# A change to a kernel

A Trainium2 kernel in raw Bass for eight cores. Each change is traced through the code before it is run; then its result is given, and at the end why.

## The inputs

From the reference program:

~~~python
kernel_name = 'mk_prb_d1_jaxref_1024_c130fe'
def setup_inputs(seed: int = 0):
    np.random.seed(seed)
    _w = jnp.asarray
    def _L0_attn_setup():
        import jax, jax.numpy as jnp
        import numpy as np
        import math
        DIM = 1024
        THETA = 10000.0
        def rope_cos_sin(seq_len, dim, dtype=jnp.float32):
            inv = 1.0 / THETA ** (jnp.arange(0, dim, 2, dtype=jnp.float32) / dim)
            t = jnp.arange(seq_len, dtype=jnp.float32)
            ang = jnp.outer(t, inv)
            return (jnp.cos(ang).astype(dtype), jnp.sin(ang).astype(dtype))
        def apply_rotary(x, cos, sin):
            B, S, D = x.shape
            xr = x[..., 0::2]
            xi = x[..., 1::2]
            or_ = xr * cos - xi * sin
            oi_ = xr * sin + xi * cos
            return jnp.stack([or_, oi_], axis=-1).reshape(B, S, D)
        key = jax.random.key(seed)
        ks = jax.random.split(key, 5)
        B, S, D = (4, 2048, DIM)
        x = jax.random.normal(ks[0], (B, S, D), dtype=jnp.float32)
        s = 1.0 / math.sqrt(D)
        wq = jax.random.normal(ks[1], (D, D), dtype=jnp.float32) * s
        wk = jax.random.normal(ks[2], (D, D), dtype=jnp.float32) * s
        wv = jax.random.normal(ks[3], (D, D), dtype=jnp.float32) * s
        wo = jax.random.normal(ks[4], (D, D), dtype=jnp.float32) * s
        return {'x': x, 'wq': wq, 'wk': wk, 'wv': wv, 'wo': wo}
    _L0_attn_in = _L0_attn_setup()
    def _L0_ffn_setup():
        import jax, jax.numpy as jnp
        import numpy as np
        HIDDEN = 1024
        N_ROUTED = 16
        N_SHARED = 2
        TOP_K = 2
        MID_R = HIDDEN // 4
        MID_S = HIDDEN // 2
        key = jax.random.key(seed)
        ks = jax.random.split(key, 8)
        s = 0.02
        return {'x': jax.random.normal(ks[0], (2, 1024, HIDDEN), dtype=jnp.float32), 'router_w': jax.random.normal(ks[1], (HIDDEN, N_ROUTED), dtype=jnp.float32) * s, 'wg_r': jax.random.normal(ks[2], (N_ROUTED, HIDDEN, MID_R), dtype=jnp.float32) * s, 'wu_r': jax.random.normal(ks[3], (N_ROUTED, HIDDEN, MID_R), dtype=jnp.float32) * s, 'wd_r': jax.random.normal(ks[4], (N_ROUTED, MID_R, HIDDEN), dtype=jnp.float32) * s, 'wg_s': jax.random.normal(ks[5], (N_SHARED, HIDDEN, MID_S), dtype=jnp.float32) * s, 'wu_s': jax.random.normal(ks[6], (N_SHARED, HIDDEN, MID_S), dtype=jnp.float32) * s, 'wd_s': jax.random.normal(ks[7], (N_SHARED, MID_S, HIDDEN), dtype=jnp.float32) * s}
    _L0_ffn_in = _L0_ffn_setup()
    _d = {
        "L0_attn_x": _L0_attn_in["x"],
        "L0_attn_wq": _L0_attn_in["wq"],
        "L0_attn_wk": _L0_attn_in["wk"],
        "L0_attn_wv": _L0_attn_in["wv"],
        "L0_attn_wo": _L0_attn_in["wo"],
        "L0_ffn_router_w": _L0_ffn_in["router_w"],
        "L0_ffn_wg_r": _L0_ffn_in["wg_r"],
        "L0_ffn_wu_r": _L0_ffn_in["wu_r"],
        "L0_ffn_wd_r": _L0_ffn_in["wd_r"],
        "L0_ffn_wg_s": _L0_ffn_in["wg_s"],
        "L0_ffn_wu_s": _L0_ffn_in["wu_s"],
        "L0_ffn_wd_s": _L0_ffn_in["wd_s"],
    }
    _x0 = _d["L0_attn_x"]
    _d["L0_attn_x"] = jax.random.normal(jax.random.fold_in(jax.random.key(seed), 1), (8, 4096, 1024), dtype=_x0.dtype)
    del _x0
    return _d
~~~

## The kernel

This version passes the check below. Parts that the changes do not touch are left out, as marked.

~~~python
import math
from contextlib import ExitStack
import numpy as np
import ml_dtypes
import concourse.bass as bass
import concourse.mybir as mybir
from concourse.bass_utils import run_bass_kernel_spmd
F32 = mybir.dt.float32
BF16 = mybir.dt.bfloat16
I32 = mybir.dt.int32
AF = mybir.ActivationFunctionType
ALU = mybir.AluOpType
AX = mybir.AxisListType
BFNP = ml_dtypes.bfloat16
S = 4096
D = 1024
NCH = 8
NE = 16
MID_R = 256
NTT = S // 512
NTOK = S // 128
NRT = 2 * S // 128 + NE - 1
SCALE = 1.0 / 32.0
EPS_LN = 1e-5
EPS_RT = 1e-9
C_ZERO, C_NHALF, C_DESC, C_ROW, C_K, C_T, C_TOK, C_P = 0, 1, 2, 18, 34, 66, 145, 177
NCST = 178
XV, REG, KEEP, END = 16512, 90240, 223360, 229344
class Chain:
    def __init__(self, eng, sem):
        self.eng, self.sem, self.n = eng, sem, 0
    def step(self, inst):
        inst.then_inc(self.sem, 1)
        self.n += 1
    def hold(self):
        self.eng.wait_ge(self.sem, self.n)
def first_plan():
    p = [("N", 0), ("N", 1), ("T", 0), ("N", 2), ("T", 1), ("N", 3), ("T", 2), ("N", 4), ("T", 3),
# ... lines 39 to 65 left out
def build():
    nc = bass.Bass("TRN2", target_bir_lowering=False)
    root = ExitStack()
    def din(name, shape, dt):
        return nc.dram_tensor(name, shape, dt, kind="ExternalInput").ap()
    def dscr(name, shape, dt):
        return nc.dram_tensor(name, shape, dt).ap()
# ... lines 73 to 87 left out
    out_d = nc.dram_tensor("out", [S + 128, D], F32, kind="ExternalOutput").ap()
# ... lines 89 to 91 left out
    def sem(stack, name):
        return stack.enter_context(nc.semaphore(name))
    def sems(stack, name, n):
        return [sem(stack, "%s%d" % (name, i)) for i in range(n)]
    slab = root.enter_context(nc.sbuf_tensor("slab", [128, END - XV], mybir.dt.uint8))
    class Area:
        def __init__(self, at, end):
            self.at, self.end = at, end
        def take(self, name, cols, dt):
            size = -(-cols * (2 if dt == BF16 else 4) // 32) * 32
            t = nc.alloc_sbuf_tensor_at(name, [128, cols], dt, offset=self.at)
            self.at += size
            assert self.at <= self.end, (name, self.at, self.end)
            return t
    keep = Area(KEEP, END)
    sqr = keep.take("squaresS", 3 * 128, BF16)
    ident, ltri, ones = sqr[:, 0:128], sqr[:, 128:256], sqr[:, 256:384]
# ... lines 109 to 116 left out
    small = keep.take("smallS", 64, F32)
    nc.const_aps.register(F32, 0.0, cst[:, C_ZERO:C_ZERO + 1])
    xv = nc.alloc_sbuf_tensor_at("xvS", [128, 9 * 4096], BF16, offset=XV)
    pall = root.enter_context(nc.psum_tensor("pall", [128, 4096], F32))
    def bank(b):
        return pall[:, b * 512:(b + 1) * 512]
    def bank16(b):
        return bank(b).bitcast(BF16)
    def xnt(tt, c):
        o = (tt + 1) * 4096 + c * 512
        return xv[:, o:o + 512]
    def run_block(tensor, vector, scalar, sync, gpsimd):
        with nc.Block() as block:
            block.tensor(tensor)
            block.vector(vector)
            block.scalar(scalar)
            block.sync(sync)
            block.gpsimd(gpsimd)
    wa_at, wb_at, wvo_at = REG + 65536, REG + 81920, REG + 98304
    stage_at, base_at = REG + 114688, REG + 126976
    def sb_at(name, cols, dt, at):
        return nc.alloc_sbuf_tensor_at(name, [128, cols], dt, offset=at)
# ... lines 139 to 141 left out
    def phase_s():
# ... lines 143 to 156 left out
        def xb(g):
            return g if g < 8 else 8 + g % 3
        def xrb(g):
            return g if g < 8 else 8 + g % 2
# ... lines 161 to 273 left out
        def scalar(act):
            act.wait_ge(s_c, 32)
            act.activation(small[:, 60:61], cst[:, C_ZERO:C_ZERO + 1], AF.Tanh)
            for p in plan:
# ... lines 278 to 286 left out
                elif p[0] == "T":
# ... lines 288 to 291 left out
                    act.copy(xv[:, o:o + 4096].rearrange("p (c t) -> p c t", c=NCH)[
                        :, :, (g % 4) * 128:(g % 4) * 128 + 128],
                        bank16(b).rearrange("p (c t) -> p c t", c=NCH)).then_inc(s_tev, 1)
                elif p[0] == "GU":
                    q = gu_no[p[1:]]
# ... lines 297 to 301 left out
                elif p[0] == "DN":
                    for h in range(2):
                        d = 8 * p[1] + 2 * p[2] + h
                        act.wait_ge(s_dn, d + 1)
                        if d >= 3:
                            act.wait_ge(s_st[d % 3], 16 * (d // 3))
                        act.copy(dst[d % 3][:, :], bank(6 + h)).then_inc(s_dne, 1)
                elif p[0] == "RT" and p[1] == 3:
                    act.wait_ge(s_lm, 1)
                    act.activation(t1[:, :], t1[:, :], AF.Exp)
                    act.activation(v32[3][:, :], v32[3][:, :], AF.Exp).then_inc(s_ex, 1)
        def vector(dve):
            own = Chain(dve, s_own)
            def do(inst):
                own.step(inst)
                own.hold()
            def over_t(v):
                return v.rearrange("p (t o) -> p t o", o=1).to_broadcast([128, NTOK, NE])
            def over_e(v):
                return v.rearrange("p (o e) -> p o e", o=1).to_broadcast([128, NTOK, NE])
            def te(a):
                return a[:, :].rearrange("p (t e) -> p t e", e=NE)
            desc = cst[:, C_DESC:C_DESC + NE]
            tok1 = cst[:, C_TOK:C_TOK + NTOK]
            def best(src, one, m):
                do(dve.reduce_max(m, te(src), AX.X))
                do(dve.tensor_tensor(te(t1), te(src), over_t(m), ALU.is_ge))
                do(dve.tensor_tensor(te(t1), te(t1), over_e(desc), ALU.mult))
                do(dve.reduce_max(v32[2][:, :], te(t1), AX.X))
                do(dve.tensor_tensor(te(one), te(t1), over_t(v32[2][:, :]), ALU.is_equal))
            def route(k):
                own.hold()
                if k == 0:
                    dve.wait_ge(s_norm, NTOK)
                    dve.wait_ge(s_tp, NTOK)
                    dve.wait_ge(s_xst[8], 16 * 12)
                    dve.wait_ge(s_xst[9], 16 * 12)
# ... lines 339 to 402 left out
                else:
                    tb = tabl[:, :].rearrange("p (t c) -> p t c", c=2)
                    do(dve.memset(tabl[:, :], 0))
                    dve.tensor_copy(tb[:, :, 0], cst[:, C_ROW:C_ROW + 1].to_broadcast([128, NRT])
                                    ).then_inc(s_pads, 1)
            sb_et = rs.take("s_et", NRT, F32)
            same = rs.take("s_same", NRT, F32)
            for p in plan:
                if p[0] == "N":
                    g = p[1]
                    s, xx = stat[g % 3], xs[xb(g)]
                    dve.wait_ge(s_x[xb(g)], 16 * (1 if g < 8 else (g - 8) // 3 + 1))
                    if g >= 3:
                        dve.wait_ge(s_norm, g - 2)
                    own.hold()
                    own.step(dve.bn_stats(s[:, 0:6], xx[:, 0:512]))
                    own.step(dve.bn_stats(s[:, 6:12], xx[:, 512:1024]))
                    own.hold()
                    own.step(dve.bn_aggr(s[:, 12:14], s[:, 0:12].rearrange("p (a b) -> p a b", a=2)))
                    own.hold()
                    own.step(dve.tensor_scalar(s[:, 14:15], s[:, 13:14], EPS_LN, None, ALU.add))
                    dve.tensor_scalar(s[:, 15:16], s[:, 12:13], -1.0, None, ALU.mult).then_inc(s_stat, 1)
                elif p[0] == "R":
                    g, n = p[1], b1_no[p]
                    dve.wait_ge(s_b1, n + 1)
                    dve.tensor_copy(lg[:, g * NE:g * NE + NE], bank(1)[:, 0:NE]).then_inc(s_b1e, 1)
                elif p[0] == "F":
                    k, n = p[1], b1_no[p]
                    dve.wait_ge(s_b1, n + 1)
                    dve.tensor_copy(wvo[:, (k // 2) * D + (k % 2) * 512:(k // 2) * D + (k % 2) * 512 + 512],
                                    bank(1)).then_inc(s_b1e, 1)
                elif p[0] == "GU":
                    tt, m = p[1:]
                    q = gu_no[p[1:]]
                    b = 2 + 2 * (q % 2)
                    dve.wait_ge(s_th, q + 1)
                    own.step(dve.scalar_tensor_tensor(th[q % 2][:, :], th[q % 2][:, :], 1.0, bank(b),
                                                      ALU.add, ALU.mult))
                    if tt >= 2 and m == 0:
                        dve.wait_ge(s_dn, 8 * (tt - 1))
                    dve.wait_ge(s_u, q + 1)
                    own.hold()
                    dve.scalar_tensor_tensor(hs[tt % 2][:, m * 512:m * 512 + 512], th[q % 2][:, :], 0.5,
                                             bank(b + 1), ALU.mult, ALU.mult).then_inc(s_h, 1)
                elif p[0] == "RT":
                    if p[1] == 0:
                        dve.wait_ge(s_b1e, NB1)
                    route(p[1])
        def gpsimd(gp):
            pn = 0
            def shared(m):
                gp.dma_start(wg[:, m * 1024:(m + 1) * 1024], wgs_d[m]).then_inc(s_w[m], 16)
                gp.dma_start(wu[:, m * 1024:(m + 1) * 1024], wus_d[m]).then_inc(s_w[m], 16)
            shared(0)
            gp.dma_start(rw[:, :], rw_d).then_inc(s_c2, 16)
            for p in plan:
                if p[0] == "N":
# ... lines 460 to 467 left out
                    gp.wait_ge(s_pown, pn)
                    gp.tensor_tensor(s[:, 17:18], s[:, 15:16], s[:, 16:17], ALU.mult).then_inc(s_pow, 1)
                    if g in (1, 3, 5):
                        shared((g + 1) // 2)
                elif p[0] == "GU":
                    tt, m = p[1:]
                    q = gu_no[p[1:]]
                    if tt == 0 and m + 4 < NCH:
                        if q:
                            gp.wait_ge(s_g, q)
                        shared(m + 4)
                    elif tt == 1 and m < 4:
                        gp.wait_ge(s_g, q)
                        for k in range(2 * m, 2 * m + 2):
                            gp.dma_start(wd[:, k * 1024:(k + 1) * 1024], wds_d[k]).then_inc(s_wd, 16)
                    elif tt in (2, 3):
                        gp.wait_ge(s_g, q)
                        if q == gu_no[2, 0]:
                            gp.wait_ge(s_tp, 8)
                            for i in range(8):
                                gp.wait_ge(s_xst[i], 16)
                        to, of, done = (wv, wv_d, s_wv) if tt == 2 else (wo, wo_d, s_wo)
                        gp.dma_start(to[:, m * D:(m + 1) * D], of[:, m * D:(m + 1) * D]).then_inc(done, 16)
                    elif tt in (6, 7):
                        gp.wait_ge(s_g, q)
                        if q == gu_no[6, 0]:
                            gp.wait_ge(s_b1, b1_no["F", 15] + 1)
                        to, of = (wk, wk_d) if tt == 6 else (wq, wq_d)
                        gp.dma_start(to[:, m * D:(m + 1) * D], of[:, m * D:(m + 1) * D]).then_inc(s_kq, 16)
            gp.dma_start(xn_d[S:S + 128, :], zero_d).then_inc(s_zero, 16)
# ... lines 498 to 503 left out
        def sync(sp):
            def load(g):
                sp.dma_start(xs[xb(g)][:, :], x_d[g * 128:g * 128 + 128, :]).then_inc(s_x[xb(g)], 16)
# ... lines 507 to 511 left out
            for p in plan:
                if p[0] == "N":
                    g = p[1]
                    sp.wait_ge(s_norm, g + 1)
                    if 8 <= g + 3 < NTOK:
                        load(g + 3)
                    sp.dma_start(xn_d[g * 128:g * 128 + 128, :], xr[xrb(g)][:, :]
                                 ).then_inc(s_xst[xrb(g)], 16)
                elif p[0] == "DN":
                    tt, j = p[1:]
                    for h in range(2):
# ... lines 523 to 534 left out
        st.close()
    kall = sb_at("kallS", NTT * 4096, BF16, REG)
    q_first = sb_at("q_first", NCH * 128, BF16, lg_at)
    s_q = sems(root, "ql", 2)
    def phase_pa():
        tab = [sb_at("p_tab%d" % i, 1536, F32, stage_at + 6144 * i) for i in range(2)]
        rot = sb_at("p_rot", 1024, F32, base_at)
        qst = sb_at("p_qst", 1024, BF16, base_at + 4096)
        s_tab, s_qst = sems(root, "p_tab", 2), sem(root, "p_qst")
        s_pair, s_rope, s_v, s_ve = sem(root, "p_pair"), sem(root, "p_rope"), sem(root, "p_v"), sem(root, "p_ve")
        s_own, s_slot, s_back = sem(root, "p_own"), sem(root, "p_slot"), sem(root, "p_back")
        NI = NTT * 4
        pairs = ((0, 1), (2, 3), (6, 7))
        def values(pe, i):
            tt, c = i // 4, i % 4
            for h in range(2):
                v = 2 * i + h
                if v >= 2:
                    pe.wait_ge(s_ve, v - 1)
                for d in range(NCH):
                    mm = pe.matmul(bank(4 + h), xnt(tt, d)[:, c * 128:c * 128 + 128],
                                   wvo[:, d * D + h * 512:d * D + h * 512 + 512],
                                   start=(d == 0), stop=(d == NCH - 1))
                mm.then_inc(s_v, 1)
        def tensor_p(pe):
            for i in range(NI):
                tt, c = i // 4, i % 4
                for kind, w in enumerate((wk, wq)):
# ... lines 563 to 571 left out
                if i >= 1:
                    values(pe, i - 1)
            values(pe, NI - 1)
        def scalar_p(act):
            for i in range(NI):
                for h in range(2):
                    act.wait_ge(s_v, 2 * i + h + 1)
                    act.copy(xv[:, i * 1024 + h * 512:i * 1024 + h * 512 + 512], bank(4 + h)
                             ).then_inc(s_ve, 1)
        def vector_p(dve):
            own = Chain(dve, s_own)
            for i in range(NI):
                tt, c = i // 4, i % 4
                tb = tab[i % 2]
                dve.wait_ge(s_tab[i % 2], 16 * (i // 2 + 1))
                for kind in range(2):
                    u = 2 * i + kind
                    b = pairs[u % 3][0] * 512
                    if kind == 0:
                        o = tt * 4096 + c * 512
                        re, im = kall[:, o:o + 512], kall[:, o + 2048:o + 2560]
                    else:
                        re, im = qst[:, 0:512], qst[:, 512:1024]
                        if i >= 1:
                            dve.wait_ge(s_qst, 32 * i)
                    dve.wait_ge(s_pair, u + 1)
                    if u >= 1:
                        dve.wait_ge(s_rope, u)
                    own.step(dve.tensor_mul(rot[:, :], pall[:, b:b + 1024], tb[:, 0:1024]))
                    own.hold()
                    own.step(dve.tensor_sub(re, rot[:, 0:512], rot[:, 512:1024]))
                    own.hold()
                    own.step(dve.tensor_mul(rot[:, :], pall[:, b:b + 1024], tb[:, 512:1536]))
                    own.hold()
                    dve.tensor_add(im, rot[:, 0:512], rot[:, 512:1024]).then_inc(s_rope, 1)
        def gpsimd_p(gp):
            for n in range(64):
                gp.wait_ge(s_pair, 3 * n // 4 + 1)
                gp.indirect_dma_start(slot_d, bass.IndirectOffsetOnAxis(ap=sidx[:, n:n + 1], axis=0),
                                      rec[:, 2 * n:2 * n + 2], None).then_inc(s_slot, 16)
            gp.wait_ge(s_slot, 16 * 64)
            gp.dma_start(tabl[:, :], slot_d.rearrange("(p t) c -> p (t c)", t=NRT)).then_inc(s_back, 16)
            gp.wait_ge(s_back, 16)
        def sync_p(sp):
            def table(i):
                sp.dma_start(tab[i % 2][:, :], tab_d[i]).then_inc(s_tab[i % 2], 16)
            table(0)
            table(1)
            for i in range(NI):
                tt, c = i // 4, i % 4
                sp.wait_ge(s_rope, 2 * i + 2)
                if i + 2 < NI:
                    table(i + 2)
                for half in range(2):
                    col = (c + 4 * half) * 128
                    sp.dma_start(q_d[4 * tt:4 * tt + 4, :, col:col + 128].rearrange("t p q -> p t q"),
                                 qst[:, half * 512:half * 512 + 512].rearrange("p (t q) -> p t q", t=4)
                                 ).then_inc(s_qst, 16)
                if i == 3:
                    sp.wait_ge(s_qst, 32 * 4)
                    sp.dma_start(q_first[:, :], q_d[0]).then_inc(s_q[0], 16)
        ar = Area(REG + 65536, KEEP)
        sc = ar.take("a_sc", S, F32)
        pr = ar.take("a_pr", S, BF16)
        qb = [q_first, ar.take("a_q1", NCH * 128, BF16)]
        ob = ar.take("a_o", D, F32)
        wgu = [ar.take("a_wgu%d" % i, 2 * NCH * MID_R, BF16) for i in range(2)]
        wdb = [ar.take("a_wd%d" % i, 2 * D, BF16) for i in range(2)]
        xg = [ar.take("a_xg%d" % i, D, BF16) for i in range(2)]
        xgt = ar.take("a_xgt", D, BF16)
        ta = ar.take("a_t", MID_R, F32)
        hh = ar.take("a_h", MID_R, BF16)
        ht = ar.take("a_ht", MID_R, BF16)
        ys = Area(XV + 8 * 8192, REG)
        yb = [ys.take("a_y%d" % i, D, F32) for i in range(2)]
        pt = [ar.take("a_pt%d" % i, 512, BF16) for i in range(3)]
        mx = small[:, 0:8]
        nmx = [small[:, 8 + i:9 + i] for i in range(2)]
        lp = [small[:, 12 + 4 * i:16 + 4 * i] for i in range(2)]
        rl = [small[:, 20 + i:21 + i] for i in range(2)]
        s_x, s_acc = sem(root, "a_xl"), sem(root, "a_acc")
        s_xg, s_wg, s_wd = sems(root, "a_xgl", 2), sems(root, "a_wgl", 2), sems(root, "a_wdl", 2)
        s_qk, s_se, s_mx, s_exp = sem(root, "a_qk"), sem(root, "a_se"), sem(root, "a_mx"), sem(root, "a_exp")
        s_t, s_te, s_av, s_oe, s_rl = sem(root, "a_t_"), sem(root, "a_te"), sem(root, "a_av"), sem(root, "a_oe"), sem(root, "a_rl")
        s_r1, s_r1e, s_r2, s_th, s_h = sem(root, "a_r1"), sem(root, "a_r1e"), sem(root, "a_r2"), sem(root, "a_th"), sem(root, "a_h_")
        s_r3, s_r3e, s_y, s_ye = sem(root, "a_r3"), sem(root, "a_r3e"), sem(root, "a_y_"), sem(root, "a_ye")
        s_own2 = sem(root, "a_own")
        B0 = 6
        NSTEP = 8 * NTOK + 9
        def stage(n):
            return ((n - B0) // 3, (n - B0) % 3) if n >= B0 else (-1, 0)
        def tensor_a(pe):
            def weigh(k):
                if k == 0:
                    pe.wait_ge(s_ve, 2 * NI)
                pe.wait_ge(s_te, k + 1)
                if k % 8 == 0 and k >= 8:
                    pe.wait_ge(s_oe, k // 8)
                for kc in range(4):
                    for h in range(2):
                        o = (4 * (k % 8) + kc) * 1024 + h * 512
                        mm = pe.matmul(bank(4 + h), pt[k % 3][:, kc * 128:kc * 128 + 128],
                                       xv[:, o:o + 512],
                                       start=(k % 8 == 0 and kc == 0), stop=(k % 8 == 7 and kc == 3))
                mm.then_inc(s_av, 1)
            def turn(k):
                pe.wait_ge(s_exp, 4 * (k // 8) + (k % 8) // 2 + 1)
                if k >= 2:
                    pe.wait_ge(s_te, k - 1)
                for kc in range(4):
                    o = (k % 8) * 512 + kc * 128
                    mm = pe.matmul(bank16(2 + k % 2)[:, kc * 128:kc * 128 + 128], pr[:, o:o + 128],
                                   ident, start=True, stop=True, is_transpose=True)
                mm.then_inc(s_t, 1)
            for n in range(NSTEP):
                i, s = n // 8, n % 8
                if i < NTOK:
                    if s == 0:
                        pe.wait_ge(s_q[i % 2], 16 * (i // 2 + 1))
                    if n == 0:
                        pe.wait_ge(s_rope, 2 * NI)
                    if n >= 2:
                        pe.wait_ge(s_se, n - 1)
                    for c in range(NCH):
                        o = s * 4096 + c * 512
                        mm = pe.matmul(bank(n % 2), qb[i % 2][:, c * 128:c * 128 + 128],
                                       kall[:, o:o + 512], start=(c == 0), stop=(c == NCH - 1))
                    mm.then_inc(s_qk, 1)
                if n >= 9 and n < 8 * NTOK:
                    weigh(n - 9)
                if 8 <= n < 8 * NTOK + 8:
                    turn(n - 8)
                if n >= 8 * NTOK:
                    weigh(n - 9)
                t, what = stage(n)
                if what == 0 and 0 <= t <= NRT:
                    if t >= 1:
                        pe.wait_ge(s_r3e, t)
                        pe.wait_ge(s_wd[(t - 1) % 2], 16 * ((t - 1) // 2 + 1))
                        for m in range(2):
                            mm = pe.matmul(bank(7), ht[:, m * 128:m * 128 + 128],
                                           wdb[(t - 1) % 2][:, m * D:m * D + 512],
                                           start=(m == 0), stop=(m == 1))
                        mm.then_inc(s_y, 1)
                    if t < NRT:
                        pe.wait_ge(s_xg[t % 2], 16 * (t // 2 + 1))
                        for c in range(NCH):
                            mm = pe.matmul(bank16(6)[:, c * 128:c * 128 + 128],
                                           xg[t % 2][:, c * 128:c * 128 + 128], ident,
                                           start=True, stop=True, is_transpose=True)
                        mm.then_inc(s_r1, 1)
                elif what == 1 and 0 <= t <= NRT:
                    if t < NRT:
                        pe.wait_ge(s_wg[t % 2], 16 * (t // 2 + 1))
                        pe.wait_ge(s_r1e, t + 1)
                        if t >= 1:
                            pe.wait_ge(s_ye, 2 * t - 1)
                        for c in range(NCH):
                            mm = pe.matmul(bank(7), xgt[:, c * 128:c * 128 + 128],
                                           wgu[t % 2][:, c * 512:(c + 1) * 512],
                                           start=(c == 0), stop=(c == NCH - 1))
                        mm.then_inc(s_r2, 1)
                    if t >= 1:
                        if t < NRT:
                            pe.wait_ge(s_r1e, t + 1)
                        for m in range(2):
                            mm = pe.matmul(bank(6), ht[:, m * 128:m * 128 + 128],
                                           wdb[(t - 1) % 2][:, m * D + 512:m * D + 1024],
                                           start=(m == 0), stop=(m == 1))
                        mm.then_inc(s_y, 1)
                elif what == 2 and 0 <= t < NRT:
                    pe.wait_ge(s_h, t + 1)
                    if t >= 1:
                        pe.wait_ge(s_ye, 2 * t)
                    for m in range(2):
                        mm = pe.matmul(bank16(6)[:, m * 128:m * 128 + 128], hh[:, m * 128:m * 128 + 128],
                                       ident, start=True, stop=True, is_transpose=True)
                    mm.then_inc(s_r3, 1)
        def scalar_a(act):
            def expo(i, k):
                if k == 0:
                    act.wait_ge(s_mx, i + 1)
                    if i >= 2:
                        act.wait_ge(s_rl, i - 1)
                if i >= 1:
                    act.wait_ge(s_t, 8 * (i - 1) + 2 * k + 2)
                act.activation(pr[:, k * 1024:(k + 1) * 1024], sc[:, k * 1024:(k + 1) * 1024], AF.Exp,
                               bias=nmx[i % 2], accum_out=lp[i % 2][:, k:k + 1]).then_inc(s_exp, 1)
            for n in range(NSTEP):
                i, s = n // 8, n % 8
                t, what = stage(n)
                if s == 0 and 1 <= i <= NTOK:
                    expo(i - 1, 2)
                if s == 1 and 1 <= i <= NTOK:
                    expo(i - 1, 3)
                if what == 0 and 0 <= t <= NRT:
                    if t >= 1:
                        act.wait_ge(s_y, 2 * t - 1)
                        if t >= 3:
                            act.wait_ge(s_acc, 16 * y_done(t - 3))
                        act.copy(yb[(t - 1) % 2][:, 0:512], bank(7)).then_inc(s_ye, 1)
                    if t < NRT:
                        act.wait_ge(s_r1, t + 1)
                        if t >= 1:
                            act.wait_ge(s_r2, t)
                        act.copy(xgt[:, :], bank16(6)).then_inc(s_r1e, 1)
                elif what == 1 and 0 <= t <= NRT:
                    if t < NRT:
                        act.wait_ge(s_r2, t + 1)
                        if t >= 1:
                            act.wait_ge(s_h, t)
                        act.activation(ta[:, :], bank(7)[:, 0:MID_R], AF.Tanh, scale=0.5).then_inc(s_th, 1)
                    if t >= 1:
                        act.wait_ge(s_y, 2 * t)
                        act.copy(yb[(t - 1) % 2][:, 512:1024], bank(6)).then_inc(s_ye, 1)
                if s == 7 and i < NTOK:
                    expo(i, 0)
                    expo(i, 1)
        def vector_a(dve):
            own = Chain(dve, s_own2)
            w_of = tabl[:, :].rearrange("p (t c) -> p t c", c=2)
            for n in range(NSTEP):
                i, s = n // 8, n % 8
                t, what = stage(n)
                if i < NTOK:
                    dve.wait_ge(s_qk, n + 1)
                    if i >= 1:
                        dve.wait_ge(s_exp, 4 * (i - 1) + s // 2 + 1)
                    dve.tensor_scalar(sc[:, s * 512:(s + 1) * 512], bank(n % 2), SCALE, None,
                                      ALU.mult, ALU.max, accum_out=mx[:, s:s + 1]).then_inc(s_se, 1)
                    if s == 7:
                        dve.wait_ge(s_se, n + 1)
                        if i >= 2:
                            dve.wait_ge(s_exp, 4 * (i - 1))
                        dve.reduce_max(nmx[i % 2], mx, AX.X, negate=True).then_inc(s_mx, 1)
                if s == 4 and 1 <= i <= NTOK:
                    dve.wait_ge(s_exp, 4 * i)
                    if i >= 3:
                        dve.wait_ge(s_oe, i - 2)
                    own.step(dve.reduce_sum(rl[(i - 1) % 2], lp[(i - 1) % 2], AX.X))
                    own.hold()
                    dve.reciprocal(rl[(i - 1) % 2], rl[(i - 1) % 2]).then_inc(s_rl, 1)
                if s == 0 and i >= 2:
                    a = i - 2
                    dve.wait_ge(s_av, 8 * a + 8)
                    dve.wait_ge(s_x, 16 * (a + 1))
                    dve.wait_ge(s_rl, a + 1)
                    dve.scalar_tensor_tensor(ob[:, :], pall[:, 4 * 512:6 * 512], rl[a % 2], ob[:, :],
                                             ALU.mult, ALU.add).then_inc(s_oe, 1)
                k = n - 8
                if 0 <= k < 8 * NTOK:
                    dve.wait_ge(s_t, k + 1)
                    if k >= 3:
                        dve.wait_ge(s_av, k - 2)
                    if k == 2:
                        dve.wait_ge(s_qst, 32 * NI)
                    dve.tensor_copy(pt[k % 3][:, :], bank16(2 + k % 2)[:, 0:512]).then_inc(s_te, 1)
                if what == 1 and 0 <= t < NRT:
                    dve.wait_ge(s_th, t + 1)
                    own.step(dve.scalar_tensor_tensor(ta[:, :], ta[:, :], 1.0, bank(7)[:, 0:MID_R],
                                                      ALU.add, ALU.mult))
                    if t >= 1:
                        dve.wait_ge(s_r3, t)
                    own.hold()
                    dve.scalar_tensor_tensor(hh[:, :], ta[:, :], w_of[:, t, 1:2].bitcast(F32),
                                             bank(7)[:, MID_R:2 * MID_R], ALU.mult, ALU.mult
                                             ).then_inc(s_h, 1)
                elif what == 2 and 0 <= t < NRT:
                    dve.wait_ge(s_r3, t + 1)
                    if t >= 1:
                        dve.wait_ge(s_y, 2 * t)
                    dve.tensor_copy(ht[:, :], bank16(6)[:, 0:MID_R]).then_inc(s_r3e, 1)
        added = []
        for n in range(NSTEP):
            t, what = stage(n)
            if n % 8 == 0 and n >= 16:
                added.append(("O", n // 8 - 2))
            if what == 1 and 1 <= t <= NRT:
                added.append(("Y", t - 1))
        def y_done(t):
            return added.index(("Y", t)) + 1
        def o_done(i):
            return added.index(("O", i)) + 1
        def gpsimd_a(gp):
            row_of = tabl[:, :].rearrange("p (t c) -> p t c", c=2)
            def rows(t):
                gp.indirect_dma_start(xg[t % 2][:, :], None, xn_d,
                                      bass.IndirectOffsetOnAxis(ap=row_of[:, t, 0:1], axis=0)
                                      ).then_inc(s_xg[t % 2], 16)
            def gate_up(t):
                gp.indirect_dma_start(wgu[t % 2][:, :], None, wgu_d,
                                      bass.IndirectOffsetOnAxis(ap=widx[:, t:t + 1], axis=0),
                                      bounds_check=last_row, oob_is_err=False).then_inc(s_wg[t % 2], 16)
            def down(t):
                gp.indirect_dma_start(wdb[t % 2][:, :], None, wdr_d,
                                      bass.IndirectOffsetOnAxis(ap=widx[:, t:t + 1], axis=0),
                                      bounds_check=last_row, oob_is_err=False).then_inc(s_wd[t % 2], 16)
            last_row = gp.to_reg(NE * 128 - 1)
            gp.wait_ge(s_v, 2 * NI)
            gp.wait_ge(s_rope, 2 * NI)
            rows(0)
            gate_up(0)
# ... lines 874 to 876 left out
            for n in range(NSTEP):
                t, what = stage(n)
                if n % 8 == 0 and n >= 16:
                    i = n // 8 - 2
                    gp.wait_ge(s_oe, i + 1)
                    if o_done(i) > 1:
                        gp.wait_ge(s_acc, 16 * (o_done(i) - 1))
                    gp.dma_start(out_d[i * 128:i * 128 + 128, :], ob[:, :], accum_op=ALU.add
                                 ).then_inc(s_acc, 16)
                if what == 0 and 0 <= t and t + 2 < NRT:
                    gp.wait_ge(s_r1, t + 1)
                    rows(t + 2)
                if what == 1 and 0 <= t <= NRT:
                    if t + 2 < NRT:
                        gp.wait_ge(s_r2, t + 1)
                        gate_up(t + 2)
                    if t >= 1:
# ... lines 894 to 896 left out
                        gp.indirect_dma_start(
                            out_d, bass.IndirectOffsetOnAxis(ap=row_of[:, t - 1, 0:1], axis=0),
                            yb[(t - 1) % 2][:, :], None, compute_op=ALU.add).then_inc(s_acc, 16)
                    if t + 1 < NRT:
                        if t >= 1:
# ... lines 902 to 904 left out
        def sync_a(sp):
            sp.wait_ge(s_pair, 2 * NI)
            sp.wait_ge(s_qst, 32 * NI)
            sp.dma_start(qb[1][:, :], q_d[1]).then_inc(s_q[1], 16)
            sp.dma_start(ob[:, :], x_d[0:128, :]).then_inc(s_x, 16)
            for i in range(NTOK):
                if i + 2 < NTOK:
                    sp.wait_ge(s_qk, 8 * (i + 1))
                    sp.dma_start(qb[i % 2][:, :], q_d[i + 2]).then_inc(s_q[i % 2], 16)
                if i >= 1:
                    sp.wait_ge(s_acc, 16 * o_done(i - 1))
                    sp.dma_start(ob[:, :], x_d[i * 128:i * 128 + 128, :]).then_inc(s_x, 16)
        def tensor(pe):
            tensor_p(pe)
            tensor_a(pe)
        def vector(dve):
            vector_p(dve)
            vector_a(dve)
        def scalar(act):
            scalar_p(act)
            scalar_a(act)
        def sync(sp):
            sync_p(sp)
            sync_a(sp)
        def gpsimd(gp):
            gpsimd_p(gp)
            gpsimd_a(gp)
        run_block(tensor, vector, scalar, sync, gpsimd)
    phase_s()
    phase_pa()
    root.close()
    return nc
def chunk_major(w):
    C = w.shape[0] // 128
    return np.ascontiguousarray(
        w.reshape(C, 128, w.shape[1]).transpose(1, 0, 2).reshape(128, -1))
# ... lines 941 to 946 left out
    def pieces(w):
        a = w.reshape(2, NCH, 128, 4, 128).transpose(0, 3, 2, 1, 4)
        return np.ascontiguousarray(a.reshape(NCH, 128, NCH * 128))
# ... lines 950 to 962 left out
def host_constants():
    squares = np.concatenate([np.eye(128), np.triu(np.ones((128, 128)), 1), np.ones((128, 128))], axis=1)
    inv = 1.0 / (10000.0 ** (np.arange(0, D, 2, dtype=np.float32) / D))
    ang = np.outer(np.arange(S, dtype=np.float32), inv)
# ... lines 967 to 974 left out
    cst[:, C_T:C_T + NRT] = np.arange(NRT)
    cst[:, C_TOK:C_TOK + NTOK] = np.arange(NTOK) * 128 + np.arange(128)[:, None] + 1
    cst[:, C_P] = np.arange(128)
    return {"cst": cst, "zeros": np.zeros((128, D), np.float32), "squares": squares.astype(BFNP), "tab": np.ascontiguousarray(tab)}
_NC_CACHE = {}
def get_nc():
    if "nc" not in _NC_CACHE:
        _NC_CACHE["nc"] = build()
    return _NC_CACHE["nc"]
# ... lines 984 to 1002 left out
~~~

## The check

Each version is built for the chip and then run in the instruction-level simulator with its race detector on. The run must end, and the outputs must be finite and agree with the reference within bounds. A version can fail by a data race, a semaphore race, a deadlock, NaN or inf, wrong values, a read of memory that it has not written, or a refusal by the build. The simulator fills memory that was never written with NaN and refuses most reads of bytes that still belong to an earlier tile.

## Change 1, to the kernel above

~~~diff
--- before.py
+++ after.py
@@ -644,15 +644,20 @@
         ht = ar.take("a_ht", MID_R, BF16)
         ys = Area(XV + 8 * 8192, REG)
         yb = [ys.take("a_y%d" % i, D, F32) for i in range(2)]
-        pt = [ar.take("a_pt%d" % i, 512, BF16) for i in range(3)]
-        mx = small[:, 0:8]
-        nmx = [small[:, 8 + i:9 + i] for i in range(2)]
-        lp = [small[:, 12 + 4 * i:16 + 4 * i] for i in range(2)]
-        rl = [small[:, 20 + i:21 + i] for i in range(2)]
+        run = ar.take("a_run", 512, F32)
+        top = ar.take("a_top", 128, F32)
+        la = [ar.take("a_l%d" % i, 128, F32) for i in range(2)]
+        ident32 = ar.take("a_ident", 128, F32)
+        one32 = small[:, 0:1]
+        mx = [small[:, 2 + i:3 + i] for i in range(2)]
+        rl = [small[:, 4 + i:5 + i] for i in range(2)]
+        turned, peak, total = bank(3)[:, 0:128], bank(3)[:, 128:256], bank(3)[:, 256:257]
         s_x, s_acc = sem(root, "a_xl"), sem(root, "a_acc")
         s_xg, s_wg, s_wd = sems(root, "a_xgl", 2), sems(root, "a_wgl", 2), sems(root, "a_wdl", 2)
-        s_qk, s_se, s_mx, s_exp = sem(root, "a_qk"), sem(root, "a_se"), sem(root, "a_mx"), sem(root, "a_exp")
-        s_t, s_te, s_av, s_oe, s_rl = sem(root, "a_t_"), sem(root, "a_te"), sem(root, "a_av"), sem(root, "a_oe"), sem(root, "a_rl")
+        s_qk, s_se, s_run, s_exp = sem(root, "a_qk"), sem(root, "a_se"), sem(root, "a_run"), sem(root, "a_exp")
+        s_top, s_tt, s_mx, s_pk, s_sub = sem(root, "a_top"), sem(root, "a_tt"), sem(root, "a_mx"), sem(root, "a_pk"), sem(root, "a_sub")
+        s_av, s_oe, s_la, s_l, s_rl = sem(root, "a_av"), sem(root, "a_oe"), sem(root, "a_la"), sem(root, "a_l"), sem(root, "a_rl")
+        s_id = sem(root, "a_id")
         s_r1, s_r1e, s_r2, s_th, s_h = sem(root, "a_r1"), sem(root, "a_r1e"), sem(root, "a_r2"), sem(root, "a_th"), sem(root, "a_h_")
         s_r3, s_r3e, s_y, s_ye = sem(root, "a_r3"), sem(root, "a_r3e"), sem(root, "a_y_"), sem(root, "a_ye")
         s_own2 = sem(root, "a_own")
@@ -664,25 +669,22 @@
             def weigh(k):
                 if k == 0:
                     pe.wait_ge(s_ve, 2 * NI)
-                pe.wait_ge(s_te, k + 1)
+                pe.wait_ge(s_exp, 4 * (k // 8) + (k % 8) // 2 + 1)
                 if k % 8 == 0 and k >= 8:
                     pe.wait_ge(s_oe, k // 8)
                 for kc in range(4):
                     for h in range(2):
                         o = (4 * (k % 8) + kc) * 1024 + h * 512
-                        mm = pe.matmul(bank(4 + h), pt[k % 3][:, kc * 128:kc * 128 + 128],
+                        mm = pe.matmul(bank(4 + h), pr[:, (k % 8) * 512 + kc * 128:(k % 8) * 512 + kc * 128 + 128],
                                        xv[:, o:o + 512],
                                        start=(k % 8 == 0 and kc == 0), stop=(k % 8 == 7 and kc == 3))
                 mm.then_inc(s_av, 1)
-            def turn(k):
-                pe.wait_ge(s_exp, 4 * (k // 8) + (k % 8) // 2 + 1)
-                if k >= 2:
-                    pe.wait_ge(s_te, k - 1)
-                for kc in range(4):
-                    o = (k % 8) * 512 + kc * 128
-                    mm = pe.matmul(bank16(2 + k % 2)[:, kc * 128:kc * 128 + 128], pr[:, o:o + 128],
-                                   ident, start=True, stop=True, is_transpose=True)
-                mm.then_inc(s_t, 1)
+            def spread(i):
+                pe.wait_ge(s_mx, i + 1)
+                if i >= 1:
+                    pe.wait_ge(s_sub, 4 * i)
+                pe.matmul(peak, mx[i % 2].to_broadcast([128, 128]), ident32[:, :],
+                          start=True, stop=True).then_inc(s_pk, 1)
             for n in range(NSTEP):
                 i, s = n // 8, n % 8
                 if i < NTOK:
@@ -690,19 +692,26 @@
                         pe.wait_ge(s_q[i % 2], 16 * (i // 2 + 1))
                     if n == 0:
                         pe.wait_ge(s_rope, 2 * NI)
-                    if n >= 2:
-                        pe.wait_ge(s_se, n - 1)
-                    for c in range(NCH):
-                        o = s * 4096 + c * 512
-                        mm = pe.matmul(bank(n % 2), qb[i % 2][:, c * 128:c * 128 + 128],
-                                       kall[:, o:o + 512], start=(c == 0), stop=(c == NCH - 1))
+                    if n >= 3:
+                        pe.wait_ge(s_se, n - 2)
+                    for kc in range(4):
+                        for c in range(NCH):
+                            o = s * 4096 + c * 512 + kc * 128
+                            mm = pe.matmul(bank(n % 3)[:, kc * 128:kc * 128 + 128], kall[:, o:o + 128],
+                                           qb[i % 2][:, c * 128:c * 128 + 128],
+                                           start=(c == 0), stop=(c == NCH - 1))
                     mm.then_inc(s_qk, 1)
-                if n >= 9 and n < 8 * NTOK:
+                if s == 0 and 1 <= i <= NTOK:
+                    spread(i - 1)
+                if n >= 9:
                     weigh(n - 9)
-                if 8 <= n < 8 * NTOK + 8:
-                    turn(n - 8)
-                if n >= 8 * NTOK:
-                    weigh(n - 9)
+                if s == 7 and 1 <= i <= NTOK:
+                    pe.wait_ge(s_la, 2 * i)
+                    if i >= 2:
+                        pe.wait_ge(s_rl, i - 1)
+                    for h in range(2):
+                        mm = pe.matmul(total, la[h][:, :], one32, start=(h == 0), stop=(h == 1))
+                    mm.then_inc(s_l, 1)
                 t, what = stage(n)
                 if what == 0 and 0 <= t <= NRT:
                     if t >= 1:
@@ -747,23 +756,34 @@
                         mm = pe.matmul(bank16(6)[:, m * 128:m * 128 + 128], hh[:, m * 128:m * 128 + 128],
                                        ident, start=True, stop=True, is_transpose=True)
                     mm.then_inc(s_r3, 1)
+                if s == 7 and i < NTOK:
+                    pe.wait_ge(s_top, i + 1)
+                    if i >= 1:
+                        pe.wait_ge(s_mx, i)
+                    else:
+                        pe.wait_ge(s_id, 2)
+                    pe.matmul(turned, top[:, :], ident32[:, :], start=True, stop=True, is_transpose=True
+                              ).then_inc(s_tt, 1)
         def scalar_a(act):
             def expo(i, k):
-                if k == 0:
-                    act.wait_ge(s_mx, i + 1)
-                    if i >= 2:
-                        act.wait_ge(s_rl, i - 1)
+                act.wait_ge(s_sub, 4 * i + k + 1)
                 if i >= 1:
-                    act.wait_ge(s_t, 8 * (i - 1) + 2 * k + 2)
+                    act.wait_ge(s_av, 8 * (i - 1) + 2 * k + 2)
+                    act.wait_ge(s_la, 2 * (i - 1) + k // 2 + 1)
                 act.activation(pr[:, k * 1024:(k + 1) * 1024], sc[:, k * 1024:(k + 1) * 1024], AF.Exp,
-                               bias=nmx[i % 2], accum_out=lp[i % 2][:, k:k + 1]).then_inc(s_exp, 1)
+                               scale=SCALE).then_inc(s_exp, 1)
             for n in range(NSTEP):
                 i, s = n // 8, n % 8
+                if s == 0 and 1 <= i <= NTOK:
+                    expo(i - 1, 0)
+                if i < NTOK:
+                    act.wait_ge(s_qk, n + 1)
+                    if i >= 1:
+                        act.wait_ge(s_exp, 4 * (i - 1) + s // 2 + 1)
+                    act.copy(sc[:, s * 512:(s + 1) * 512], bank(n % 3)).then_inc(s_se, 1)
+                if s in (1, 3, 5) and 1 <= i <= NTOK:
+                    expo(i - 1, (s + 1) // 2)
                 t, what = stage(n)
-                if s == 0 and 1 <= i <= NTOK:
-                    expo(i - 1, 2)
-                if s == 1 and 1 <= i <= NTOK:
-                    expo(i - 1, 3)
                 if what == 0 and 0 <= t <= NRT:
                     if t >= 1:
                         act.wait_ge(s_y, 2 * t - 1)
@@ -784,48 +804,64 @@
                     if t >= 1:
                         act.wait_ge(s_y, 2 * t)
                         act.copy(yb[(t - 1) % 2][:, 512:1024], bank(6)).then_inc(s_ye, 1)
-                if s == 7 and i < NTOK:
-                    expo(i, 0)
-                    expo(i, 1)
         def vector_a(dve):
             own = Chain(dve, s_own2)
             w_of = tabl[:, :].rearrange("p (t c) -> p t c", c=2)
+            def less(i, k):
+                part = sc[:, k * 1024:(k + 1) * 1024].rearrange("p (k q) -> p k q", q=128)
+                if k == 0:
+                    dve.wait_ge(s_pk, i + 1)
+                dve.wait_ge(s_se, 8 * i + 8)
+                dve.tensor_sub(part, part, peak.rearrange("p (o q) -> p o q", o=1).to_broadcast([128, 8, 128])
+                               ).then_inc(s_sub, 1)
+            def add_up(i, h):
+                dve.wait_ge(s_exp, 4 * i + 2 * h + 2)
+                if i >= 1:
+                    dve.wait_ge(s_l, i)
+                dve.reduce_sum(la[h][:, :], pr[:, h * 2048:(h + 1) * 2048].rearrange("p (k q) -> p q k", q=128),
+                               AX.X).then_inc(s_la, 1)
+            dve.wait_ge(s_qst, 32 * NI)
+            dve.tensor_copy(ident32[:, :], ident).then_inc(s_id, 1)
+            dve.tensor_copy(one32, ones[:, 0:1]).then_inc(s_id, 1)
             for n in range(NSTEP):
                 i, s = n // 8, n % 8
                 t, what = stage(n)
+                if s == 0 and 1 <= i <= NTOK:
+                    less(i - 1, 0)
                 if i < NTOK:
-                    dve.wait_ge(s_qk, n + 1)
-                    if i >= 1:
-                        dve.wait_ge(s_exp, 4 * (i - 1) + s // 2 + 1)
-                    dve.tensor_scalar(sc[:, s * 512:(s + 1) * 512], bank(n % 2), SCALE, None,
-                                      ALU.mult, ALU.max, accum_out=mx[:, s:s + 1]).then_inc(s_se, 1)
+                    dve.wait_ge(s_se, n + 1)
+                    if s == 1:
+                        if i >= 1:
+                            dve.wait_ge(s_top, i)
+                        dve.tensor_max(run[:, :], sc[:, 0:512], sc[:, 512:1024]).then_inc(s_run, 1)
+                    elif s >= 2:
+                        dve.wait_ge(s_run, 7 * i + s - 1)
+                        dve.tensor_max(run[:, :], run[:, :], sc[:, s * 512:(s + 1) * 512]).then_inc(s_run, 1)
                     if s == 7:
-                        dve.wait_ge(s_se, n + 1)
+                        dve.wait_ge(s_run, 7 * i + 7)
+                        if i >= 1:
+                            dve.wait_ge(s_tt, i)
+                        dve.reduce_max(top[:, :], run[:, :].rearrange("p (k q) -> p q k", q=128), AX.X
+                                       ).then_inc(s_top, 1)
+                        dve.wait_ge(s_tt, i + 1)
                         if i >= 2:
-                            dve.wait_ge(s_exp, 4 * (i - 1))
-                        dve.reduce_max(nmx[i % 2], mx, AX.X, negate=True).then_inc(s_mx, 1)
-                if s == 4 and 1 <= i <= NTOK:
-                    dve.wait_ge(s_exp, 4 * i)
-                    if i >= 3:
-                        dve.wait_ge(s_oe, i - 2)
-                    own.step(dve.reduce_sum(rl[(i - 1) % 2], lp[(i - 1) % 2], AX.X))
-                    own.hold()
-                    dve.reciprocal(rl[(i - 1) % 2], rl[(i - 1) % 2]).then_inc(s_rl, 1)
+                            dve.wait_ge(s_pk, i - 1)
+                        dve.reduce_max(mx[i % 2], turned, AX.X).then_inc(s_mx, 1)
+                if s in (1, 3, 5) and 1 <= i <= NTOK:
+                    less(i - 1, (s + 1) // 2)
+                if s in (2, 6) and 1 <= i <= NTOK:
+                    add_up(i - 1, s // 4)
                 if s == 0 and i >= 2:
                     a = i - 2
+                    dve.wait_ge(s_l, a + 1)
+                    if a >= 2:
+                        dve.wait_ge(s_oe, a - 1)
+                    dve.reciprocal(rl[a % 2], total).then_inc(s_rl, 1)
                     dve.wait_ge(s_av, 8 * a + 8)
                     dve.wait_ge(s_x, 16 * (a + 1))
                     dve.wait_ge(s_rl, a + 1)
                     dve.scalar_tensor_tensor(ob[:, :], pall[:, 4 * 512:6 * 512], rl[a % 2], ob[:, :],
                                              ALU.mult, ALU.add).then_inc(s_oe, 1)
-                k = n - 8
-                if 0 <= k < 8 * NTOK:
-                    dve.wait_ge(s_t, k + 1)
-                    if k >= 3:
-                        dve.wait_ge(s_av, k - 2)
-                    if k == 2:
-                        dve.wait_ge(s_qst, 32 * NI)
-                    dve.tensor_copy(pt[k % 3][:, :], bank16(2 + k % 2)[:, 0:512]).then_inc(s_te, 1)
                 if what == 1 and 0 <= t < NRT:
                     dve.wait_ge(s_th, t + 1)
                     own.step(dve.scalar_tensor_tensor(ta[:, :], ta[:, :], 1.0, bank(7)[:, 0:MID_R],
~~~

### Trace

1. The diff, hunk by hunk.
 - Allocations: `pt`, `nmx` and `lp` go. `run`, `top`, `la[2]` and `ident32` come from `ar`; `one32`, `mx` and `rl` sit in `small` columns 0 to 5; `turned`, `peak` and `total` share bank 3. `s_t` and `s_te` go; `s_run`, `s_top`, `s_tt`, `s_pk`, `s_sub`, `s_la`, `s_l` and `s_id` come.
 - Tensor: `weigh` reads `pr` directly, scores are keys by queries in bank `n % 3`, and `spread`, the `total` matmuls and the `turned` transpose are added.
 - Scalar: it evacuates scores into `sc` and does the exponentials without bias or accumulator.
 - Vector: `less`, `add_up`, the running max, and the reciprocal from `total`.

2. Space. `Area(REG + 65536, KEEP)` holds 223360 - 155776 = 67584 bytes. sc 16384, pr 8192, a_q1 2048, ob 4096, wgu 16384, wdb 8192, xg 4096, xgt 2048, ta 1024, hh 512 and ht 512 make 63488. run 2048, top 512, la 1024 and ident 512 add 4096. The total is 67584, and the assert is `<=`, so it fits with nothing spare.

3. Old owners of those bytes. `rot` covers area offsets 61440 to 65536 and `qst` 65536 to 67584. `run` lies on the tail of `rot`; `top`, `la` and `ident32` lie on `qst`. Could the first write meet a store still reading `qst`? `dve.wait_ge(s_qst, 32 * NI)` precedes `tensor_copy(ident32...)`, and two stores per i at 16 each give exactly that total. `run` is first written at n=1 after `s_se` 2, behind `s_qk`, behind `s_rope` 2*NI. The wait formerly at k == 2 is therefore hoisted, not lost.

4. Arithmetic. Scores: the stationary operand is `kall` at `s*4096 + c*512 + kc*128` and the moving one is `qb` chunk c, so out[key, query] lands at column kc*128+q. `weigh` uses `pr` `[key, query]` with `xv` row 4*(k%8)+kc, the same key block. `top` is [key partition, query]; its transpose reduced along X gives the max of query q on partition q. `spread` gives out[m, n] = mx[n] for every m. `less` subtracts before Exp with `scale=SCALE`, which is softmax of scaled scores. `total` is the sum over partitions of both `la` halves, per query, matching the partition layout of banks 4 and 5. All sums are F32.

5. Operand legality. `tensor_sub` has one PSUM input. Transposing F32 `top` to an F32 bank keeps the dtype. `spread` and `total` have F32 on both sides. Each score or `total` group stays in one bank. The Exp keeps its default bias.

6. Accumulation bits. By the Trainium skill's PSUM page, a starting matmul clears bits of its whole bank, not data. The four kc groups each finish eight matmuls before the next starts. In bank 3 the `total` pair is adjacent, and `turned` and `peak` are single matmuls. No open group is disturbed.

7. Can PE write bank 3 while Vector reads it? For block i: `spread(i)` waits `s_mx` i+1 (read of `turned` done) and `s_sub` 4*i (older peak reads done). `total` at n=8i+7 waits `s_la` 2*i; those sums follow `s_exp` 4*i, which follows `s_sub` 4*i, so all `peak` reads ended. It also waits `s_rl` i-1, so the old `total` was read. `turned(i)` follows in the queue and waits `s_top` i+1. Reciprocal of `total(a)` runs at n=8(a+2), after `less(a+1, 0)` waited `s_pk` a+2, so `spread(a+1)` is complete; the next PE write needs `s_rl` a+1. Every pair is ordered.

8. Score banks. n=3 waits `s_se` 1, the evacuation of n=0; n=100 waits 98, that of n=97. At n=0 `s_rope` 2*NI frees banks 0 to 3 from the rope phase. Only Scalar reads 0 to 2 now.

9. Buffer reuse. Scalar's copy of block i, s waits `s_exp` 4(i-1)+s//2+1, so the old part was consumed. `expo` waits `s_av` 8(i-1)+2k+2, covering blocks 2k and 2k+1 of `pr`, and `s_la` for the half containing k. `run` restarts after `s_top` i; `top` after `s_tt` i; `mx[i%2]` after `s_pk` i-1; `la` after `s_l` i; `rl[a%2]` after `s_oe` a-1. The count 7*i+s-1 at s=2 is 7i+1, matching the one max already done. Before `less`, Vector has waited `s_run` 7i+7, so its own reads of `sc` are complete.

10. Does any step wait on a later one? Block 0: Vector at n=7 posts `s_top` 1, then waits `s_tt` 1; PE posts it at the end of n=7, after routing, which besides GpSimd's loads needs only n-1 events of Vector and Scalar (`s_h`, `s_r3e`, `s_r1e`, `s_ye`). At n=8 PE scores (needs `s_se` 6), spreads, weighs nothing; Vector does `less(0,0)`; Scalar does `expo(0,0)`, then its copy. n=9: `weigh(0)` needs `s_exp` 1, posted at n=8. Copy s=2 needs exp k=1, issued at s=1; s=4 needs k=2 from s=3; s=6 needs k=3 from s=5.
 Middle, j=10: `weigh(80)` at n=89 needs `s_oe` 10, posted by Vector at n=88, needing `s_l` 10 from n=87 and `s_av` 80 from PE at n=88, after `spread(10)`. Its `s_la` 20 comes at n=86 from exponentials at n=85.

11. The end. i=32: exponentials at n=256, 257, 259, 261; sums at 258 and 262; `total(31)` at n=263 with `s_la` 64 and `s_rl` 31 (posted at n=256). n=264: `weigh(255)` under `s_exp` 128, then Vector reads `total` and posts `s_oe` 32. All steps exist, since NSTEP is 265.

12. First reads. `ident32` and `one32` are covered by `s_id` 2 before `turned(0)`, and later PE uses follow in its queue. Semaphores with new counts each have one incrementing engine. The GpSimd lines left out are unaltered and use none of the removed names.

13. Weighing. No fault was followed to failure. The riskiest access is `total` in bank 3 beside `peak` reads, closed by `pe.wait_ge(s_la, 2 * i)` with `s_rl`. What remains is small: an area filled to the byte, and the builder's acceptance of a broadcast stationary operand. The forecast is a pass.

Verdict before the run: it passes the check (chance of passing: 87 in 100).

### Result

The version passed the check.

## Why change 1 passed

A near version failed with a data race:

~~~text
PsumBankConflict: PSUM bank conflict (core 0): DVE READ(pall) and the earlier Activation READ(pall) both use PSUM bank 0, partitions 0-31, and nothing orders them: the earlier instruction is Activation instruction #260 and engine DVE is only synchronized with Activation instructions through #257.
Prior Instruction I-23203 : ACT TensorCopy out=[dt.float32@a_sc_4598_set:[[4096, 128], [1, 512]]] in=[dt.float32@pall_set:[[4096, 128], [1, 512]]]  update:S[a_se]++1
Current Instruction I-20756 : DVE TensorCopy out=[dt.float32@a_run_4614_set:[[512, 128], [1, 512]]] in=[dt.float32@pall_set:[[4096, 128], [1, 512]]]  update:S[a_run]++1
~~~

From that version to this one (the hunks that bear on the fault; 3 others are left out):

~~~diff
--- before.py
+++ after.py
@@ -695,5 +695,4 @@
                     if n >= 3:
                         pe.wait_ge(s_se, n - 2)
-                        pe.wait_ge(s_run, n - 2)
                     for kc in range(4):
                         for c in range(NCH):
@@ -833,15 +830,14 @@
                     less(i - 1, 0)
                 if i < NTOK:
-                    dve.wait_ge(s_qk, n + 1)
-                    if n >= 1:
-                        dve.wait_ge(s_run, n)
-                    if s == 0:
+                    dve.wait_ge(s_se, n + 1)
+                    if s == 1:
                         if i >= 1:
                             dve.wait_ge(s_top, i)
-                        dve.tensor_copy(run[:, :], bank(n % 3)).then_inc(s_run, 1)
-                    else:
-                        dve.tensor_max(run[:, :], run[:, :], bank(n % 3)).then_inc(s_run, 1)
+                        dve.tensor_max(run[:, :], sc[:, 0:512], sc[:, 512:1024]).then_inc(s_run, 1)
+                    elif s >= 2:
+                        dve.wait_ge(s_run, 7 * i + s - 1)
+                        dve.tensor_max(run[:, :], run[:, :], sc[:, s * 512:(s + 1) * 512]).then_inc(s_run, 1)
                     if s == 7:
-                        dve.wait_ge(s_run, n + 1)
+                        dve.wait_ge(s_run, 7 * i + 7)
                         if i >= 1:
                             dve.wait_ge(s_tt, i)
~~~

The easiest place to break was the score banks. Scalar evacuates them with `act.copy(sc[:, s * 512:(s + 1) * 512], bank(n % 3)).then_inc(s_se, 1)`, and the running max needs the same scores on Vector.

The near version had Vector wait for `dve.wait_ge(s_qk, n + 1)` and for its own counts in `s_run` and `s_top`, but not for Scalar's copy of step n, and then read `bank(n % 3)` itself. Nothing ordered that read with Scalar's copy of the same bank. The message names the pair: Activation TensorCopy into `a_sc` and DVE TensorCopy into `a_run`, both reading `pall` in bank 0, partitions 0-31. A DVE `tensor_copy` into `run` is the near version's s == 0 case.

The rule is in the message and on the Trainium skill's PSUM page: two engines on one bank and quadrant at the same time collide, reads against reads included.

In the passing version `dve.wait_ge(s_se, n + 1)` follows Scalar's copy, and `tensor_max` takes its operands from `sc` in SBUF. Scalar is then the only reader of banks 0 to 2 in the attention loop, and the tensor engine's `pe.wait_ge(s_se, n - 2)` alone covers reuse of a bank. In bank 3 the tensor engine's `s_mx`, `s_sub`, `s_la` and `s_rl` waits and Vector's `s_tt`, `s_pk` and `s_l` waits keep writes and reads apart.

The trace in hindsight. The forecast was right. Step 8 decided it: "Only Scalar reads 0 to 2 now" is the fact the near version lacked, though the step did not quote Vector's `s_se` wait or its move to `sc`. Recounts hold: 63488 + 4096 = 67584 bytes; n=3 waits 1; n=100 waits 98; `7*i+s-1` is 7i+1 at s=2; NSTEP is 265. Step 13 ranked bank 3's `total` as riskiest, whereas the near version's run failed in bank 0. The pass settles its doubts about the full area and the broadcast stationary operand for the build and simulator; no run on a chip is shown. Step 12 concerns partly left-out GpSimd lines.

To carry over. When a change gives a second engine an interest in a PSUM result, check whether both engines read the bank itself with only the producer's semaphore between them; two unordered reads of one bank and quadrant can already collide.
